# A change to a kernel

A Trainium2 kernel in raw Bass for eight cores. Each change is traced through the code before it is run; then its result is given, and at the end why.

## The inputs

From the reference program:

~~~python
kernel_name = 'mk_seq_postln_d1_jaxref_1024_a810b8'
def setup_inputs(seed: int = 0):
    np.random.seed(seed)
    _w = jnp.asarray
    def _L0_attn_setup():
        import jax, jax.numpy as jnp
        import numpy as np
        D_MODEL = 1024
        NUM_HEADS = 16
        B, S = (1, 4096)
        key = jax.random.key(seed)
        kx, kq, kk, kv, ko = jax.random.split(key, 5)
        std = (1.0 / D_MODEL) ** 0.5
        def trunc(k):
            return std * jax.random.truncated_normal(k, -3.0, 3.0, (D_MODEL, D_MODEL), dtype=jnp.float32)
        return {'x': jax.random.normal(kx, (B, S, D_MODEL), dtype=jnp.float32), 'W_Q': trunc(kq), 'W_K': trunc(kk), 'W_V': trunc(kv), 'W_O': trunc(ko)}
    _L0_attn_in = _L0_attn_setup()
    def _L0_ffn_setup():
        import jax, jax.numpy as jnp
        import numpy as np
        DIM = 1024
        HID = 2816
        E = 8
        TOP_K = 2
        EPS = 1e-06
        def _rmsnorm(x, w):
            var = jnp.mean(jnp.square(x), axis=-1, keepdims=True)
            return x * jax.lax.rsqrt(var + EPS) * w
        key = jax.random.key(seed)
        ks = jax.random.split(key, 5)
        x = jax.random.normal(ks[0], (4, 2048, DIM), dtype=jnp.float32)
        norm_weight = jnp.ones((DIM,), dtype=jnp.float32)
        router_weight = jax.random.normal(ks[1], (E, DIM), dtype=jnp.float32) * 0.02
        gate_up_weight = jax.random.normal(ks[2], (E, 2 * HID, DIM), dtype=jnp.float32) * (0.02 / np.sqrt(E))
        down_weight = jax.random.normal(ks[3], (E, DIM, HID), dtype=jnp.float32) * (0.02 / np.sqrt(E))
        residual_alpha = jnp.float32(1.0)
        return {'x': x, 'norm_weight': norm_weight, 'router_weight': router_weight, 'gate_up_weight': gate_up_weight, 'down_weight': down_weight, 'residual_alpha': residual_alpha}
    _L0_ffn_in = _L0_ffn_setup()
    _d = {
        "L0_attn_x": _L0_attn_in["x"],
        "L0_attn_W_Q": _L0_attn_in["W_Q"],
        "L0_attn_W_K": _L0_attn_in["W_K"],
        "L0_attn_W_V": _L0_attn_in["W_V"],
        "L0_attn_W_O": _L0_attn_in["W_O"],
        "L0_ffn_norm_weight": _L0_ffn_in["norm_weight"],
        "L0_ffn_router_weight": _L0_ffn_in["router_weight"],
        "L0_ffn_gate_up_weight": _L0_ffn_in["gate_up_weight"],
        "L0_ffn_down_weight": _L0_ffn_in["down_weight"],
        "L0_ffn_residual_alpha": _L0_ffn_in["residual_alpha"],
    }
    _x0 = _d["L0_attn_x"]
    _d["L0_attn_x"] = jax.random.normal(jax.random.fold_in(jax.random.key(seed), 1), (4, 4096, 1024), dtype=_x0.dtype)
    del _x0
    return _d
~~~

## The kernel

This version passes the check below. Parts that the changes do not touch are left out, as marked.

~~~python
import numpy as np
import concourse.bass as bass
import concourse.mybir as mybir
from concourse.bass_utils import run_bass_kernel_spmd
F32 = mybir.dt.float32
BF16 = mybir.dt.bfloat16
I32 = mybir.dt.int32
AF = mybir.ActivationFunctionType
ALU = mybir.AluOpType
AX = mybir.AxisListType
D = 1024
S = 4096
B = 4
HID = 2816
E = 8
TOK = 2048
HC = HID // 128
NT = TOK // 128
def steps_of(s):
    full = [[(c, 0, 512, 0)] for c in range(8 * s + 1)] + [[(8 * s + 4, 0, 512, 0)]]
    return full + [[(8 * s + 1, 128, 384, 0)], [(8 * s + 5, 128, 384, 0)],
                   [(8 * s + 2, 256, 256, 0), (8 * s + 6, 256, 256, 256)],
                   [(8 * s + 3, 384, 128, 0), (8 * s + 7, 384, 128, 128)]]
STEPS = [(s, k, p) for s in range(4) for k, p in enumerate(steps_of(s))]
NST = len(STEPS)
S0 = [sum(len(steps_of(x)) for x in range(s)) for s in range(5)]
NPAIR = 8
SHIFT = 36.0
LAST_ROW = {False: ("R", 7), True: ("R", 11)}
UNITS_AT = {
    (0, 4): [("K", 0)],
    (1, 4): [("K", 1)], (1, 6): [("K", 2)], (1, 8): [("K", 3)], (1, 10): [("K", 4)], (1, 12): [("K", 5)],
    (2, 4): [("K", 6)], (2, 5): [("R", 0)], (2, 6): [("K", 7)], (2, 7): [("R", 1)], (2, 8): [("Q", 0)], (2, 9): [("R", 2)],
    (2, 10): [("Q", 1)], (2, 11): [("R", 3)], (2, 12): [("Q", 2)], (2, 13): [("R", 4)], (2, 14): [("Q", 3)], (2, 15): [("R", 5)],
    (2, 16): [("V", 0)], (2, 17): [("R", 6)], (2, 18): [("R", 7)], (2, 19): [("V", 1)], (2, 21): [("V", 2)],
    (3, 4): [("R", 8)], (3, 5): [("V", 3)], (3, 6): [("R", 9)], (3, 8): [("R", 10)], (3, 9): [("V", 4)], (3, 10): [("R", 11)],
    (3, 13): [("V", 5)], (3, 14): [("B", 0)], (3, 17): [("V", 6)], (3, 21): [("V", 7)],
}
LN_STEPS = {1: (7, 9, 11, 13), 2: (8, 12, 16, 20), 3: (8, 12, 16, 20)}
WO_STEPS = {1: (4, 5, 6, 7, 8, 9, 10, 11), 2: (4, 6, 8, 10, 12, 14, 16, 18), 3: (4, 6, 8, 10, 12, 14, 16, 18)}
TR_STEPS = {5: 0, 7: 1, 9: 2, 11: 3, 13: 4, 15: 5, 17: 6, 19: 7}
LG_STEPS = {9: 0, 13: 1, 17: 2, 20: 3}
TAIL = [("W", 0, 24), ("T", 0, 16), ("W", 0, 25), ("T", 0, 17), ("W", 0, 26), ("W", 0, 27), ("L", 0, 8), ("T", 0, 18), ("N", 0, 12),
        ("T", 0, 19), ("W", 0, 28), ("W", 0, 29), ("L", 0, 9), ("T", 0, 20), ("N", 0, 13), ("T", 0, 21), ("W", 0, 30), ("W", 0, 31),
        ("L", 0, 10), ("T", 0, 22), ("N", 0, 14), ("T", 0, 23), ("T", 0, 24), ("L", 0, 11), ("T", 0, 25), ("N", 0, 15)] + [
            ("T", 0, 26), ("L", 0, 12), ("T", 0, 27), ("T", 0, 28), ("L", 0, 13), ("T", 0, 29), ("T", 0, 30), ("L", 0, 14), ("T", 0, 31), ("L", 0, 15)]
def units_at(j, s, k):
    if j < NPAIR - 1:
        return [(u, j + 1, 8 * (j % 2) + i if u == "V" else i) for u, i in UNITS_AT.get((s, k), [])
                if u != "V" or j < NPAIR - 2]
    out = []
    if s > 0 and k in WO_STEPS[s]:
        out.append(("W", 0, 8 * (s - 1) + WO_STEPS[s].index(k)))
    if s > 1 and k in TR_STEPS:
        out.append(("T", 0, 8 * (s - 2) + TR_STEPS[k]))
    if s > 1 and k in LG_STEPS:
        out.append(("L", 0, 4 * (s - 2) + LG_STEPS[k]))
    return out
def first_units():
    out = []
    for hw in range(8):
        out.append(("K", 0, hw))
        if hw % 2 == 0:
            out.append(("Q", 0, hw // 2))
        out += [("V", 0, 2 * hw), ("V", 0, 2 * hw + 1), ("R", 0, hw)]
        if hw % 2 == 0:
            out.append(("R", 0, 8 + hw // 2))
    return out + [("B", 0, 0)]
UNO = {}
UEND = []
for u_ in first_units():
    UNO[u_] = len(UNO)
NFIRST = len(UNO)
for j_ in range(NPAIR):
    for s_, k_, _ in STEPS:
        for u_ in units_at(j_, s_, k_):
            UNO[u_] = len(UNO)
        if k_ == S0[s_ + 1] - S0[s_] - 1:
            UEND.append(len(UNO))
for u_ in TAIL:
    if u_[0] != "N":
        UNO[u_] = len(UNO)
NUNIT = len(UNO)
ROWS = [u for u in UNO if u[0] == "R"]
ROWNO = {u: i for i, u in enumerate(ROWS)}
def token_index(half):
    return np.concatenate([np.arange(128) + 128 * (8 * w + 2 * i + half) for w in range(4) for i in range(4)])
NBIG, NSML = 8, 7
TILES = [(512 * i, 512) for i in range(NBIG)] + [(512 * NBIG + 256 * i, 256) for i in range(NSML)]
SLOTS = 512 * NBIG + 256 * NSML
ROWS0 = [sum(n // 128 for _, n in TILES[:i]) for i in range(len(TILES) + 1)]
RG = 18
RW = 28
NEV = 3
TURN_AT = [6, 10, 14, 18]
STG = [hc for hc in range(HC) if hc % 11 not in (1, 3, 5, 7, 9)]
NSTG = len(STG)
C_IOTA, C_TIE, C_THR, C_HC, C_LOW, C_ID2 = 0, 8, 16, 32, 54, 118
NCST = 120
def build_nc():
    nc = bass.Bass("TRN2", target_bir_lowering=False)
    xw = nc.dram_tensor("xw", [8 * 128, 8 * 512], F32, kind="ExternalInput").ap()
    xo = nc.dram_tensor("xo", [TOK, D], F32, kind="ExternalInput").ap()
    wqk = nc.dram_tensor("wqk", [8 * 128, 2 * D], F32, kind="ExternalInput").ap()
    wv = nc.dram_tensor("wv", [4 * 128, 8 * 256], F32, kind="ExternalInput").ap()
    wo = nc.dram_tensor("wo", [128, 8 * D], F32, kind="ExternalInput").ap()
    am = nc.dram_tensor("am", [128, 256], F32, kind="ExternalInput").ap()
    rtt = nc.dram_tensor("rtt", [128, 8 * E], F32, kind="ExternalInput").ap()
    nwt = nc.dram_tensor("nwt", [128, 8], F32, kind="ExternalInput").ap()
    idn = nc.dram_tensor("idn", [128, 128], F32, kind="ExternalInput").ap()
    blk = nc.dram_tensor("blk", [128, 2], F32, kind="ExternalInput").ap()
    nwb = nc.dram_tensor("nwb", [128, D], F32, kind="ExternalInput").ap()
    alb = nc.dram_tensor("alb", [128, 1], F32, kind="ExternalInput").ap()
    wgu = nc.dram_tensor("wgu", [E * HID, 2 * D], F32, kind="ExternalInput").ap()
    wdn = nc.dram_tensor("wdn", [E * HID, D], F32, kind="ExternalInput").ap()
    cst = nc.dram_tensor("cst", [128, NCST], F32, kind="ExternalInput").ap()
    tri = nc.dram_tensor("tri", [128, 256], F32, kind="ExternalInput").ap()
    xres = nc.dram_tensor("xres", [TOK, D], F32, kind="Internal").ap()
    xs = nc.dram_tensor("xs", [SLOTS, D], BF16, kind="Internal").ap()
    wgub = nc.dram_tensor("wgub", [E * NSTG * 128, 2 * D], BF16, kind="Internal").ap()
    wdnb = nc.dram_tensor("wdnb", [E * NSTG * 128, D], BF16, kind="Internal").ap()
    ys = nc.dram_tensor("ys", [SLOTS, D], F32, kind="Internal").ap()
    out = nc.dram_tensor("out", [TOK, D], F32, kind="ExternalOutput").ap()
    cur = [(nc.sbuf_base + 63) // 64 * 64]
    def place(name, shape, dt):
        off = (cur[0] + 63) // 64 * 64
        cur[0] = off + int(np.prod(shape[1:])) * (2 if dt == BF16 else 4)
        assert cur[0] <= nc.sbuf_top, name
        return nc.alloc_sbuf_tensor_at(name, shape, dt, offset=off).ap()
    def place_at(name, shape, dt, off):
        assert off + int(np.prod(shape[1:])) * (2 if dt == BF16 else 4) <= nc.sbuf_top, name
        return nc.alloc_sbuf_tensor_at(name, shape, dt, offset=off).ap()
    smalls = place("smalls", [128, 8], F32)
    stat = place("stat", [128, 10 * NT], F32)
    lgs = place("lgs", [128, NT * E], F32)
    cs = place("cs", [128, NCST], F32)
    trib = place("trib", [128, 256], BF16)
    alsb = place("alsb", [128, 1], F32)
    mbf = place("mbf", [128, NT * E], BF16)
    rs = [place(f"rs{i}", [128, 64], F32) for i in range(12)]
    pos1 = place("pos1", [128, NT], I32)
    pos2 = place("pos2", [128, NT], I32)
    widx = place("widx", [128, 15 * HC], I32)
    idb = place("idb", [128, 128], BF16)
    widxs = place("widxs", [128, 15 * NSTG], I32)
    zt = place("zt", [128, 256], BF16)
    cw1 = place("cw1", [128, NT], F32)
    cw2 = place("cw2", [128, NT], F32)
    amb = place("amb", [128, 256], BF16)
    blkb = place("blkb", [128, 2], BF16)
    ones2 = place("ones2", [2, 128], F32)
    wrt = place("wrt", [128, 8 * E], F32)
    nwtb = place("nwtb", [128, 8], F32)
    kqm = place("kqm", [2, 16], F32)
    bnd = [place(f"bnd{i}", [128, 4], F32) for i in range(2)]
    oY = (cur[0] + 63) // 64 * 64
    xsb = place("xsb", [128, 8 * 4096], BF16)
    y_sb = place("y_sb", [128, 8 * TOK], BF16)
    oK = (cur[0] + 63) // 64 * 64
    kT, qT, vv = [], [], []
    for i in range(2):
        kT.append(place(f"kT{i}", [128, S], BF16))
        qT.append(place(f"qT{i}", [128, TOK], BF16))
        vv.append(place(f"vv{i}", [128, 32 * 384], BF16))
    pt = [place(f"pt{i}", [128, 1024], BF16) for i in range(3)]
    oW = (cur[0] + 63) // 64 * 64
    wqkb = [place(f"wqkb{i}", [128, 2 * D], BF16) for i in range(2)]
    wvb = [place(f"wvb{i}", [128, 8 * 256], BF16) for i in range(2)]
    sq = [place(f"sq{i}", [128, 512], BF16) for i in range(2)]
    oL = (cur[0] + 63) // 64 * 64
    lnS = place("lnS", [128, 512], F32)
    rden = place("rden", [128, 512], F32)
    endA = cur[0]
    cur[0] = oY
    wob = place("wob", [128, 8 * D], BF16)
    xh = [place(f"xh{i}", [128, D], F32) for i in range(8)]
    xot = [place(f"xot{i}", [128, D], F32) for i in range(2)]
    nwsb = place("nwsb", [128, D], F32)
    ident = place("ident", [128, 128], F32)
    assert cur[0] <= oY + 8 * 4096 * 2
    ntok = place_at("ntok", [128, NT * D], BF16, oK)
    rw = [place_at(f"rw{i}", [128, NT * E], F32, oL + 512 * i) for i in range(8)]
    xhT = [place_at(f"xhT{i}", [128, D], F32, oW + 4096 * i) for i in range(2)]
    sqd1 = place_at("sqd1", [128, D], BF16, oW + 16384)
    cur[0] = oY
    xt = [place(f"xt{i}", [128, 8 * 512], BF16) for i in range(2)]
    hid = place("hid", [128, HC * 512], BF16)
    oG = (cur[0] + 63) // 64 * 64
    gu = [place(f"gu{i}", [128, 2 * D], BF16) for i in range(RG)]
# ... lines 190 to 200 left out
    sc = [nc.alloc_psum_tensor(f"sc{i}", [128, 1024], F32).ap() for i in range(2)]
    pa = [nc.alloc_psum_tensor(f"pa{i}", [128, 1024], F32).ap() for i in range(2)]
    pb = [t[:, h * 512:(h + 1) * 512] for t in sc + pa for h in range(2)]
    turned = pb[7].bitcast(BF16)
    def vones(buf, c, hh):
        o = c * 384 + hh // 2 * 192 + hh % 2 * 64
        return vv[buf][:, o:o + 128]
    def sem(name):
        return nc.alloc_semaphore(name=name)
# ... lines 210 to 215 left out
    l_rt = sem("l_rt")
    l_wot = sem("l_wot")
    l_nw = sem("l_nw")
    l_al = sem("l_al")
# ... lines 220 to 235 left out
    l_out = [sem(f"l_out{i}") for i in range(2)]
    p_u1 = sem("p_u1")
    p_qk = sem("p_qk")
    p_pv = sem("p_pv")
    p_rank = sem("p_rank")
    p_tr = sem("p_tr")
# ... lines 242 to 280 left out
    NQK = NPAIR * NST
    ST = [stat[:, i * NT:(i + 1) * NT] for i in range(10)]
    sA, sB, nmean, ssq, lnv, rstd, msq, lnm, r2s = ST[:9]
    def col(a, tt):
        return a[:, tt:tt + 1]
    def masked_no(n):
        j, i = n // NST, n % NST
        s, k, _ = STEPS[i]
        d = max(0, k - 8 * s + 1)
        return 32 * j + 8 * s + (0, 1, 2, 3, 4, 6, 8)[d]
    def unit_bank(slot, u):
        return pb[4 + 2 * ((slot + 1) % 2) + u % 2]
    def tensor_program(e):
        def unit(slot, key):
            kind, j, i = key
            u = UNO[key]
            o = unit_bank(slot, u)
            if u >= 2:
# ... lines 299 to 301 left out
            if kind == "K" or kind == "Q":
                hw = i if kind == "K" else 2 * i
                c0 = D if kind == "K" else 0
                e.wait_ge(l_wqk[j % 2], 16 * (j // 2 + 1))
                e.wait_ge(l_x[hw], 16)
# ... lines 307 to 309 left out
            elif kind == "V":
                g = j // 2 if j == 0 else (j + 1) // 2
                e.wait_ge(l_wv[g % 2], 16 * (g // 2 + 1))
                e.wait_ge(l_x[i // 2], 16)
# ... lines 314 to 335 left out
            elif kind == "L":
                e.wait_ge(v_u1, UNO[("T", 0, 2 * i + 1)] + 1)
                for dc in range(8):
                    m = e.matmul(o[:, 0:E], xhT[i % 2][:, dc * 128:(dc + 1) * 128], wrt[:, dc * E:(dc + 1) * E],
                                 start=(dc == 0), stop=(dc == 7))
            else:
                tt, half = i // 2, i % 2
                if i == 0:
                    e.wait_ge(l_wot, 16)
                if i % 8 == 0:
                    e.wait_ge(v_y, 2 * (4 * 7 + tt // 4 + 1))
                for ic in range(8):
                    m = e.matmul(o[:, :], y_sb[:, ic * TOK + tt * 128:ic * TOK + (tt + 1) * 128],
                                 wob[:, ic * D + half * 512:ic * D + half * 512 + 512], start=(ic == 0), stop=(ic == 7))
            m.then_inc(p_u1, 1)
        def scores(n):
            j, i = n // NST, n % NST
            s, k, parts = STEPS[i]
            if n >= 2:
                e.wait_ge(a_exp, n - 1)
            if i == 0:
                e.wait_ge(v_u1, max(UNO[("K", j, 7)], UNO[("Q", j, 3)]) + 1)
            for x, (c, q0, w, c0) in enumerate(parts):
                for hh in range(2):
# ... lines 360 to 363 left out
        def values(n):
            j, i = n // NST, n % NST
            s, k, parts = STEPS[i]
            slot = 4 * j + s
# ... lines 368 to 370 left out
            if k == 0:
                e.wait_ge(v_u1, UEND[slot - 1] if slot > 0 else NFIRST)
                if slot >= 2:
                    e.wait_ge(v_y, 2 * (slot - 1))
            last = i + 1 == S0[s + 1]
            for x, (c, q0, w, c0) in enumerate(parts):
                for hh in range(2):
                    m = e.matmul(pa[slot % 2][:, hh * 512 + q0:hh * 512 + 512], vones(j // 2 % 2, c, 2 * (j % 2) + hh),
                                 pt[n % 3][:, hh * 512 + c0:hh * 512 + c0 + w], start=(k == 0 and x == 0),
                                 stop=(last and x == len(parts) - 1))
            m.then_inc(p_pv, 1)
        e.wait_ge(v_const, 1)
        for key in first_units():
            unit(-1, key)
        scores(0)
        for n in range(NQK):
            j, i = n // NST, n % NST
            s, k, _ = STEPS[i]
            if n + 1 < NQK:
                scores(n + 1)
            for key in units_at(j, s, k):
                unit(4 * j + s, key)
            if n > 0:
                values(n - 1)
        values(NQK - 1)
        e.wait_ge(a_exp, NQK)
        for key in TAIL:
            if key[0] != "N":
# ... lines 399 to 403 left out
        def turn(r):
            e.wait_ge(l_row[r % 4], 16 * (r // 4 + 1))
            if r > 0:
                e.wait_ge(v_xt, r)
            for dc in range(8):
                m = e.transpose(turned[:, dc * 128:(dc + 1) * 128], xrow[r % 4][:, dc * 128:(dc + 1) * 128], idb[:, :])
            m.then_inc(p_tr, 1)
# ... lines 411 to 414 left out
        dn = 0
        for i, (base, n) in enumerate(TILES):
            x = xt[i % 2]
            e.wait_ge(v_xt, ROWS0[i + 1])
            for hc in range(HC):
                g = HC * i + hc
                e.wait_ge(l_gu[g % RG], 16 * (g // RG + 1))
                if g >= 2:
# ... lines 423 to 432 left out
                m.then_inc(p_u, 1)
                if i + 1 < len(TILES) and hc in TURN_AT[0:TILES[i + 1][1] // 128]:
                    turn(ROWS0[i + 1] + TURN_AT.index(hc))
            for tq in range(n // 128):
                for half in range(2):
                    if dn >= 3:
                        e.wait_ge(v_ev, dn - 2)
                    for hc in range(HC):
                        w = HC * i + hc
                        if tq == 0 and half == 0:
                            e.wait_ge(l_wd[w % RW], 16 * (w // RW + 1))
                            e.wait_ge(v_hid, w + 1)
                        m = e.matmul(pb[4 + dn % 3][:, :], hid[:, hc * 512 + tq * 128:hc * 512 + (tq + 1) * 128],
                                     wd[w % RW][:, half * 512:half * 512 + 512], start=(hc == 0), stop=(hc == HC - 1))
                    m.then_inc(p_d, 1)
                    dn += 1
    def scalar_program(e):
        def bound(j):
            b = bnd[j % 2]
            e.wait_ge(v_bm, j + 1)
            e.activation(b[:, 1:2], b[:, 0:1], AF.Ln, bias=smalls[:, 2:3]).then_inc(a_bl, 1)
            e.wait_ge(a_bl, j + 1)
            e.activation(b[:, 2:3], b[:, 1:2], AF.Exp, scale=0.5).then_inc(a_bd, 1)
        def denominator(slot):
            e.wait_ge(p_pv, slot // 4 * NST + S0[slot % 4 + 1])
            if slot >= 1:
                e.wait_ge(a_rl, slot)
            e.activation(lnS[0:64, :], pa[slot % 2][64:128, 0:512], AF.Ln).then_inc(a_lnl, 1)
            e.activation(lnS[64:128, :], pa[slot % 2][0:64, 512:1024], AF.Ln).then_inc(a_lnl, 1)
            e.wait_ge(a_lnl, 2 * slot + 2)
            if slot >= 1:
                e.wait_ge(v_y, 2 * slot)
            e.activation(rden[:, :], lnS[:, :], AF.Exp, scale=-1.0).then_inc(a_rl, 1)
# ... lines 466 to 478 left out
        bound(0)
        for n in range(NQK):
            j, i = n // NST, n % NST
            s, k, parts = STEPS[i]
            w = sum(p[2] for p in parts)
            e.wait_ge(p_qk, n + 1)
            if n >= 3:
                e.wait_ge(p_pv, n - 2)
            if i == 0:
                e.wait_ge(v_bound, j + 1)
            e.activation(pt[n % 3].rearrange("p (h q) -> p h q", h=2)[:, :, 0:w],
                         sc[n % 2].rearrange("p (h q) -> p h q", h=2)[:, :, 0:w], AF.Exp, scale=0.125,
                         bias=bnd[j % 2][:, 3:4]).then_inc(a_exp, 1)
            if k == 1 and n > 1:
                denominator(4 * j + s - 1)
            if (s, k) == (3, 17) and j < NPAIR - 1:
                bound(j + 1)
            if j == NPAIR - 1 and s > 0 and k in LN_STEPS[s]:
                moments(4 * (s - 1) + LN_STEPS[s].index(k))
        denominator(4 * NPAIR - 1)
        for tt in range(12, 16):
            moments(tt)
        n = 2 * NT
        e.wait_ge(v_lg, 1)
        e.activation(rw[1][:, :], rw[0][:, :], AF.Exp).then_inc(a_ue, 1)
        for i, (base, nn) in enumerate(TILES):
            for hc in range(HC):
                g = HC * i + hc
                e.wait_ge(p_g, g + 1)
                if g >= 2:
# ... lines 509 to 527 left out
    def vector_program(e):
        steps = [0]
        def step(op):
            steps[0] += 1
            op.then_inc(v_step, 1)
            e.wait_ge(v_step, steps[0])
# ... lines 534 to 542 left out
        def unit(slot, key):
            kind, j, i = key
            u = UNO[key]
            o = unit_bank(slot, u)
            e.wait_ge(p_u1, u + 1)
            if kind == "K":
                if j >= 2:
                    e.wait_ge(p_qk, (j - 1) * NST)
                e.tensor_copy(kT[j % 2][:, i * 512:(i + 1) * 512], o[:, :]).then_inc(v_u1, 1)
            elif kind == "Q":
                if j >= 2:
                    e.wait_ge(p_qk, (j - 1) * NST)
                e.tensor_copy(qT[j % 2][:, i * 512:(i + 1) * 512], o[:, :]).then_inc(v_u1, 1)
            elif kind == "V":
                g = j // 2 if j == 0 else (j + 1) // 2
                if g >= 2:
                    e.wait_ge(p_pv, 2 * (g - 1) * NST)
                e.tensor_copy(vv[g % 2][:, 2 * i * 384:(2 * i + 2) * 384].rearrange("p (c a w) -> p c a w", c=4, a=3)[:, :, 0:3:2, :],
                              o.rearrange("p (c a w) -> p c a w", c=4, a=2)).then_inc(v_u1, 1)
            elif kind == "R":
                if i == 0 and j > 0:
                    e.wait_ge(p_u1, UNO[("B", j - 1, 0)] + 1)
                e.tensor_reduce(kqm[:, i:i + 1], o[0:2, :], axis=AX.X, op=ALU.max).then_inc(v_u1, 1)
                if (kind, i) == LAST_ROW[j > 0]:
# ... lines 567 to 571 left out
            elif kind == "B":
                if j >= 2:
                    e.wait_ge(a_exp, (j - 1) * NST)
                e.tensor_reduce(bnd[j % 2][:, 0:1], o[:, 0:2], axis=AX.X, op=ALU.max).then_inc(v_u1, 1)
                e.engine_nop().then_inc(v_bm, 1)
            elif kind == "T":
                tt, half = i // 2, i % 2
                if tt >= 2:
                    e.wait_ge(p_u1, UNO[("L", 0, tt - 2)] + 1)
                e.tensor_copy(xhT[tt % 2][:, half * 512:half * 512 + 512], o[:, :]).then_inc(v_u1, 1)
            elif kind == "L":
                e.wait_ge(a_rstd, 2 * i + 2)
                e.tensor_scalar(lgs[:, i * E:(i + 1) * E], o[:, 0:E], col(r2s, i), None, ALU.mult).then_inc(v_u1, 1)
            else:
                tt, half = i // 2, i % 2
                if half == 0:
                    e.wait_ge(l_xo[tt % 2], 16 * (tt // 2 + 1))
                    if tt >= 8:
                        e.wait_ge(l_xres, 16 * (tt - 7))
                        e.wait_ge(p_u1, UNO[("T", 0, 2 * (tt - 8) + 1)] + 1)
                e.scalar_tensor_tensor(xh[tt % 8][:, half * 512:half * 512 + 512], o[:, :], 1.0,
                                       xot[tt % 2][:, half * 512:half * 512 + 512], ALU.mult, ALU.add,
                                       accum_out=col(sA if half == 0 else sB, tt)).then_inc(v_u1, 1)
                if half == 1:
                    e.wait_ge(v_u1, u + 1)
                    step(e.tensor_scalar(col(nmean, tt), col(sA, tt), col(sB, tt), -1.0 / D, ALU.add, ALU.mult))
                    e.engine_nop().then_inc(v_z1, 1)
        def minus_bound(j):
            e.wait_ge(a_bd, j + 1)
            e.tensor_scalar(bnd[j % 2][:, 3:4], bnd[j % 2][:, 2:3], -0.125, SHIFT, ALU.mult, ALU.add).then_inc(v_bound, 1)
        def weighted(slot):
            j, s = slot // 4, slot % 4
            e.wait_ge(a_rl, slot + 1)
            for hh in range(2):
                e.tensor_tensor(y_sb[hh * 64:(hh + 1) * 64, j * TOK + s * 512:j * TOK + (s + 1) * 512],
                                pa[slot % 2][hh * 64:(hh + 1) * 64, hh * 512:(hh + 1) * 512],
                                rden[hh * 64:(hh + 1) * 64, :], ALU.mult).then_inc(v_y, 1)
        def normed(tt):
            e.wait_ge(a_rstd, 2 * tt + 1)
            e.tensor_scalar(col(msq, tt), col(ssq, tt), col(rstd, tt), col(rstd, tt), ALU.mult, ALU.mult).then_inc(v_var, 1)
            e.tensor_scalar(xh[tt % 8][:, :], xh[tt % 8][:, :], col(nmean, tt), col(rstd, tt), ALU.add, ALU.mult).then_inc(v_xh, 1)
            e.wait_ge(a_rstd, 2 * tt + 2)
            e.wait_ge(v_xh, tt + 1)
            e.scalar_tensor_tensor(ntok[:, tt * D:(tt + 1) * D], xh[tt % 8][:, :], col(r2s, tt), nwsb[:, :],
                                   ALU.mult, ALU.mult).then_inc(v_ntok, 1)
# ... lines 617 to 620 left out
        e.wait_ge(l_am, 16)
        for n in range(NQK):
            j, i = n // NST, n % NST
            s, k, parts = STEPS[i]
            slot = 4 * j + s
            for x, (c, q0, w, c0) in enumerate(parts):
                if k >= 8 * s:
                    m0 = 0 if c % 8 < 4 else 128
                    e.wait_ge(a_exp, n + 1)
                    p3 = pt[n % 3].rearrange("p (h q) -> p h q", h=2)[:, :, c0:c0 + 128]
                    e.tensor_tensor(p3, p3, amb[:, m0:m0 + 128].unsqueeze(1).to_broadcast([128, 2, 128]), ALU.mult).then_inc(v_msk, 1)
            for key in units_at(j, s, k):
                unit(slot, key)
            if k == 2 and n > 2:
                weighted(slot - 1)
            if (s, k) == (3, 19) and j < NPAIR - 1:
                minus_bound(j + 1)
            if j == NPAIR - 1 and s == 0 and k == 3:
                e.wait_ge(l_nw, 16)
                e.wait_ge(l_rt, 32)
                for dc in range(8):
                    e.tensor_scalar(wrt[:, dc * E:(dc + 1) * E], wrt[:, dc * E:(dc + 1) * E], nwtb[:, dc:dc + 1], None, ALU.mult)
            if j == NPAIR - 1 and s > 0 and k in LN_STEPS[s]:
                normed(4 * (s - 1) + LN_STEPS[s].index(k))
        weighted(4 * NPAIR - 1)
        for key in TAIL:
            if key[0] == "N":
                normed(key[2])
            else:
                unit(32, key)
        e.wait_ge(v_u1, NUNIT)
        e.wait_ge(l_al, 16)
        step(e.tensor_scalar(alsb[:, :], alsb[:, :], -0.5, 2.0, ALU.max, ALU.min))
        step(e.tensor_scalar_mul(alsb[:, :], alsb[:, :], 0.5))
        def t3(a):
            return a.rearrange("p (t e) -> p t e", e=E)
        def over_e(a):
            return a.unsqueeze(2).to_broadcast([128, NT, E])
        def over_t(a):
            return a.unsqueeze(1).to_broadcast([128, NT, E])
        iota = cs[:, C_IOTA:C_IOTA + E]
        c16 = [rs[i][:, 0:NT] for i in range(8)]
# ... lines 663 to 668 left out
        step(e.scalar_tensor_tensor(t3(cand), t3(eq), -1000.0, over_t(iota), ALU.mult, ALU.add))
        step(e.tensor_reduce(c16[1], t3(cand), axis=AX.X, op=ALU.min))
        step(e.tensor_tensor(t3(mk1), t3(cand), over_e(c16[1]), ALU.is_equal))
        step(e.scalar_tensor_tensor(pp2[:, :], mk1[:, :], -2.0, u[:, :], ALU.mult, ALU.add))
        step(e.tensor_reduce(c16[2], t3(pp2), axis=AX.X, op=ALU.max))
        step(e.tensor_tensor(t3(eq), t3(pp2), over_e(c16[2]), ALU.is_equal))
        step(e.scalar_tensor_tensor(t3(cand), t3(eq), -1000.0, over_t(iota), ALU.mult, ALU.add))
        step(e.tensor_reduce(c16[3], t3(cand), axis=AX.X, op=ALU.min))
        step(e.tensor_tensor(t3(mk2), t3(cand), over_e(c16[3]), ALU.is_equal))
        e.tensor_tensor(mbf[:, :], mk1[:, :], mk2[:, :], ALU.add).then_inc(v_m, 1)
# ... lines 679 to 688 left out
        for d in (1, 2, 4, 8):
            e.tensor_copy(nxt[:, 0:d * E], cur_[:, 0:d * E])
            step(e.tensor_tensor(nxt[:, d * E:], cur_[:, d * E:], cur_[:, 0:(NT - d) * E], ALU.add))
            cur_, nxt = nxt, (sb if nxt is sa else sa)
        step(e.tensor_tensor(rank[:, :], rank[:, :], cur_[:, :], ALU.add))
        step(e.tensor_tensor(rank[:, :], rank[:, :], tot[:, :], ALU.subtract))
        cnt = cur_[:, (NT - 1) * E:NT * E]
        def s8(i):
            return rs[i][:, 0:E]
        full, rem, key, tmp, give, cf, sm, cum = [s8(i) for i in range(8)]
        lim, dif = s8(8), s8(9)
# ... lines 700 to 729 left out
        step(e.tensor_reduce(tex[:, 8:15], rw[7][:, 64:120].rearrange("p (a b) -> p a b", a=7), axis=AX.X, op=ALU.add))
        step(e.tensor_scalar(tex[:, 8:15], tex[:, 8:15], 7.0, None, ALU.min))
        step(e.scalar_tensor_tensor(widxs.rearrange("p (a b) -> p a b", a=15), tex.unsqueeze(2).to_broadcast([128, 15, NSTG]), float(NSTG * 128),
                                    cs[:, C_HC:C_HC + NSTG].unsqueeze(1).to_broadcast([128, 15, NSTG]), ALU.mult, ALU.add))
        e.scalar_tensor_tensor(widx.rearrange("p (a b) -> p a b", a=15), tex.unsqueeze(2).to_broadcast([128, 15, HC]), float(HID),
                               cs[:, C_HC:C_HC + HC].unsqueeze(1).to_broadcast([128, 15, HC]), ALU.mult, ALU.add).then_inc(v_idx, 1)
        step(e.tensor_tensor(tmp, cum, sm, ALU.subtract))
        step(e.tensor_scalar(tmp, tmp, 256.0, 512.0 * NBIG, ALU.mult, ALU.add))
        step(e.tensor_tensor(tmp, tmp, lim, ALU.subtract))
        step(e.tensor_tensor(dif, tmp, key, ALU.subtract))
# ... lines 740 to 748 left out
        step(e.tensor_copy(pos1[:, :], rs[0][:, 0:NT]))
        e.tensor_copy(pos2[:, :], rs[1][:, 0:NT]).then_inc(v_pos, 1)
        def turned_out(i, tq):
            n = TILES[i][1]
            e.wait_ge(p_tr, ROWS0[i] + tq + 1)
            if i >= 2:
                e.wait_ge(p_u, HC * (i - 1))
            e.tensor_copy(xt[i % 2][:, 0:8 * n].rearrange("p (c t) -> p c t", c=8)[:, :, tq * 128:(tq + 1) * 128],
                          turned.rearrange("p (c t) -> p c t", c=8)).then_inc(v_xt, 1)
        for tq in range(4):
            turned_out(0, tq)
        dn = 0
        for i, (base, n) in enumerate(TILES):
            for hc in range(HC):
                g = HC * i + hc
                e.wait_ge(a_sil, g + 1)
                e.wait_ge(p_u, g + 1)
                if i > 0 and hc == 0:
                    e.wait_ge(p_d, 2 * ROWS0[i])
                e.tensor_mul(hid[:, hc * 512:hc * 512 + n], sil[g % 2][:, 0:n], pb[2 + g % 2][:, 0:n]).then_inc(v_hid, 1)
                if i + 1 < len(TILES) and hc in TURN_AT[0:TILES[i + 1][1] // 128]:
                    turned_out(i + 1, TURN_AT.index(hc))
            for tq in range(n // 128):
                for half in range(2):
                    r = dn // 2
                    e.wait_ge(p_d, dn + 1)
                    if half == 0 and r >= NEV:
                        e.wait_ge(l_ys[r % NEV], 16 * (r // NEV))
                    e.tensor_copy(ev[r % NEV][:, half * 512:half * 512 + 512], pb[4 + dn % 3][:, :]).then_inc(v_ev, 1)
                    dn += 1
        def shift(tt):
            k = tt % 3
            e.wait_ge(a_rstd, 2 * NT + tt + 1)
            e.tensor_tensor(rs[4][:, k:k + 1], rs[0][:, 2 * k:2 * k + 1], rs[3][:, k:k + 1], ALU.mult).then_inc(v_rstd, 1)
        for tt in range(NT):
            k = tt % 3
            e.wait_ge(l_xr[k], 16 * (tt // 3 + 1))
            e.wait_ge(l_y1[k], 16 * (tt // 3 + 1))
            if tt >= 3:
                e.wait_ge(a_out, tt - 2)
            step(e.scalar_tensor_tensor(zb[k][:, :], y1[k][:, :], cw1[:, tt:tt + 1], xr[k][:, :], ALU.mult, ALU.add))
            e.wait_ge(l_y2[k], 16 * (tt // 3 + 1))
            step(e.scalar_tensor_tensor(zb[k][:, :], y2[k][:, :], cw2[:, tt:tt + 1], zb[k][:, :], ALU.mult, ALU.add,
                                        accum_out=rs[5][:, k:k + 1]))
            e.engine_nop().then_inc(v_z, 1)
            e.tensor_scalar(rs[0][:, 2 * k:2 * k + 1], rs[5][:, k:k + 1], -1.0 / D, None, ALU.mult).then_inc(v_mean, 1)
            if tt >= 1:
                shift(tt - 1)
        shift(NT - 1)
    def gpsimd_program(e):
        def load_wqk(j):
            e.dma_start(out=wqkb[j % 2][:, :], in_=wqk[j * 128:(j + 1) * 128, :]).then_inc(l_wqk[j % 2], 16)
        def load_wv(g):
            e.dma_start(out=wvb[g % 2][:, :], in_=wv[g * 128:(g + 1) * 128, :]).then_inc(l_wv[g % 2], 16)
        def load_x(hw):
            e.dma_start(out=xsb[:, hw * 4096:(hw + 1) * 4096], in_=xw[hw * 128:(hw + 1) * 128, :]).then_inc(l_x[hw], 16)
        def stage(i):
            ex, k, part = i // (2 * NSTG), i // 2 % NSTG, i % 2
            r0, r1 = (ex * HC + STG[k]) * 128, (ex * NSTG + k) * 128
            if part == 0:
                e.dma_start(out=wgub[r1:r1 + 128, :], in_=wgu[r0:r0 + 128, :]).then_inc(l_stg, 16)
            else:
                e.dma_start(out=wdnb[r1:r1 + 128, :], in_=wdn[r0:r0 + 128, :]).then_inc(l_stg, 16)
        load_wqk(0)
        load_x(0)
        load_wv(0)
        load_x(1)
        e.dma_start(out=blkb[:, :], in_=blk[:, :]).then_inc(l_blk, 16)
        for hw in range(2, 8):
            load_x(hw)
        e.dma_start(out=amb[:, :], in_=am[:, :]).then_inc(l_am, 16)
        e.dma_start(out=trib[:, :], in_=tri[:, :]).then_inc(l_tri, 16)
        e.dma_start(out=idb[:, :], in_=idn[:, :]).then_inc(l_idb, 16)
        load_wqk(1)
        load_wv(1)
        def square(key):
            _, j, i = key
            r = ROWNO[key]
            src = UNO[("K", j, i)] if i < 8 else UNO[("Q", j, i - 8)]
            e.wait_ge(v_u1, src + 1)
            if r >= 2:
                e.wait_ge(p_u1, UNO[ROWS[r - 2]] + 1)
            t = kT[j % 2][:, i * 512:(i + 1) * 512] if i < 8 else qT[j % 2][:, (i - 8) * 512:(i - 7) * 512]
            e.tensor_tensor(sq[r % 2][:, :], t, t, ALU.mult).then_inc(g_sq, 1)
        for key in ROWS[0:12]:
            square(key)
        staged = 0
        for n in range(NQK):
            j, i = n // NST, n % NST
            s, k, _ = STEPS[i]
            if staged < 2 * E * NSTG and n % 2 == 1:
                e.wait_ge(p_pv, n)
                stage(staged)
                staged += 1
            for kind, jn, i in units_at(j, s, k):
                if kind == "K" or kind == "Q":
                    square(("R", jn, i if kind == "K" else 8 + i))
                if (kind, i) == ("Q", 3) and jn <= NPAIR - 2:
                    load_wqk(jn + 1)
                    if jn % 2 == 0 and jn + 2 <= 6:
                        e.wait_ge(p_u1, UNO[("V", jn - 2, 15)] + 1)
                        load_wv(jn // 2 + 1)
        e.wait_ge(p_u1, UNO[("K", 7, 7)] + 1)
        e.wait_ge(p_u1, UNO[("Q", 7, 3)] + 1)
        e.dma_start(out=wob.rearrange("p (c n) -> p c n", c=8), in_=wo.rearrange("p (c n) -> p c n", c=8)).then_inc(l_wot, 16)
        e.wait_ge(v_idx, 1)
        e.wait_ge(l_xres, 16 * NT)
        def rows_of(g, table, staged):
            i, hc = g // HC, g % HC
            if hc in STG:
                k = NSTG * i + STG.index(hc)
                return staged, widxs[:, k:k + 1]
            return table, widx[:, g:g + 1]
        def load_gu(g):
            if g >= RG:
                e.wait_ge(p_u, g - RG + 1)
            table, rows = rows_of(g, wgu, wgub)
            e.indirect_dma_start(out=gu[g % RG][:, :], out_offset=None, in_=table,
                                 in_offset=bass.IndirectOffsetOnAxis(ap=rows, axis=0)).then_inc(l_gu[g % RG], 16)
        def load_wd(w):
            if w >= RW:
                i = (w - RW) // HC
                e.wait_ge(p_d, 2 * ROWS0[i + 1])
            table, rows = rows_of(w, wdn, wdnb)
            e.indirect_dma_start(out=wd[w % RW][:, :], out_offset=None, in_=table,
                                 in_offset=bass.IndirectOffsetOnAxis(ap=rows, axis=0)).then_inc(l_wd[w % RW], 16)
        e.wait_ge(v_pos, 1)
        e.wait_ge(l_zero, 16)
        for tt in range(NT):
            for pos in (pos1, pos2):
                e.indirect_dma_start(out=xs, out_offset=bass.IndirectOffsetOnAxis(ap=pos[:, tt:tt + 1], axis=0),
                                     in_=ntok[:, tt * D:(tt + 1) * D], in_offset=None).then_inc(l_sc, 16)
        e.wait_ge(l_sc, 16 * 2 * NT)
        e.wait_ge(l_stg, 16 * 2 * E * NSTG)
        NG = HC * len(TILES)
        w = 0
        for g in range(NG):
            load_gu(g)
            while w < NG and w <= g - HC // 2:
                load_wd(w)
                w += 1
        while w < NG:
            load_wd(w)
            w += 1
        for k in range(NEV):
            e.wait_ge(l_ys[k], 16 * len(range(k, ROWS0[-1], NEV)))
        for tt in range(NT):
            if tt >= 3:
                e.wait_ge(v_z, tt - 2)
            e.indirect_dma_start(out=y1[tt % 3][:, :], out_offset=None, in_=ys,
                                 in_offset=bass.IndirectOffsetOnAxis(ap=pos1[:, tt:tt + 1], axis=0)).then_inc(l_y1[tt % 3], 16)
            e.indirect_dma_start(out=y2[tt % 3][:, :], out_offset=None, in_=ys,
                                 in_offset=bass.IndirectOffsetOnAxis(ap=pos2[:, tt:tt + 1], axis=0)).then_inc(l_y2[tt % 3], 16)
    def sync_program(e):
        e.dma_start(out=cs[:, :], in_=cst[:, :]).then_inc(l_cst, 16)
        e.wait_ge(v_const, 1)
        e.wait_ge(l_x[7], 16)
        e.dma_start(out=xs.rearrange("(p r) (a b) -> p (r a) b", p=128, b=256),
                    in_=zt.unsqueeze(1).to_broadcast([128, SLOTS // 128 * 4, 256])).then_inc(l_zero, 16)
        e.dma_start(out=alsb[:, :], in_=alb[:, :]).then_inc(l_al, 16)
        e.dma_start(out=wrt[:, :], in_=rtt[:, :]).then_inc(l_rt, 16)
        e.dma_start(out=nwtb[:, :], in_=nwt[:, :]).then_inc(l_rt, 16)
        e.wait_ge(p_u1, UNO[("K", 7, 7)] + 1)
        e.wait_ge(p_u1, UNO[("Q", 7, 3)] + 1)
        e.dma_start(out=nwsb[:, :], in_=nwb[:, :]).then_inc(l_nw, 16)
        e.dma_start(out=ident[:, :], in_=idn[:, :]).then_inc(l_idn, 16)
        for i in range(2):
            e.dma_start(out=xot[i][:, :], in_=xo[i * 128:(i + 1) * 128, :]).then_inc(l_xo[i], 16)
        for tt in range(NT):
            if tt + 2 < NT:
                e.wait_ge(v_z1, tt + 1)
                e.dma_start(out=xot[tt % 2][:, :], in_=xo[(tt + 2) * 128:(tt + 3) * 128, :]).then_inc(l_xo[tt % 2], 16)
            e.wait_ge(v_xh, tt + 1)
            e.dma_start(out=xres[tt * 128:(tt + 1) * 128, :], in_=xh[tt % 8][:, :]).then_inc(l_xres, 16)
        def load_rows(i):
            base, n = TILES[i]
            for tq in range(n // 128):
                r = ROWS0[i] + tq
                if r >= 4:
                    e.wait_ge(p_tr, r - 3)
                e.dma_start(out=xrow[r % 4][:, :], in_=xs[base + tq * 128:base + (tq + 1) * 128, :]).then_inc(l_row[r % 4], 16)
        e.wait_ge(l_sc, 16 * 2 * NT)
        e.wait_ge(l_xres, 16 * NT)
        load_rows(0)
        load_rows(1)
        for i, (base, n) in enumerate(TILES):
            if i + 2 < len(TILES):
                load_rows(i + 2)
            for tq in range(n // 128):
                r = ROWS0[i] + tq
                e.wait_ge(v_ev, 2 * (r + 1))
                e.dma_start(out=ys[base + tq * 128:base + (tq + 1) * 128, :], in_=ev[r % NEV][:, :]).then_inc(l_ys[r % NEV], 16)
        e.wait_ge(p_u, HC * len(TILES))
        for tt in range(NT + 2):
            if tt < NT:
                if tt >= 3:
                    e.wait_ge(v_z, tt - 2)
                e.dma_start(out=xr[tt % 3][:, :], in_=xres[tt * 128:(tt + 1) * 128, :]).then_inc(l_xr[tt % 3], 16)
            if tt >= 2:
                o = tt - 2
                e.wait_ge(a_out, o + 1)
                e.dma_start(out=out[o * 128:(o + 1) * 128, :], in_=outsb[o % 2][:, :]).then_inc(l_out[o % 2], 16)
        e.wait_ge(l_out[0], 16 * 8)
        e.wait_ge(l_out[1], 16 * 8)
    with nc.Block() as block:
        @block.sync
        def _(e):
            sync_program(e)
        @block.gpsimd
        def _(e):
            gpsimd_program(e)
        @block.vector
        def _(e):
            vector_program(e)
        @block.scalar
        def _(e):
            scalar_program(e)
        @block.tensor
        def _(e):
            tensor_program(e)
    return nc
def kernel(L0_attn_x, L0_attn_W_Q, L0_attn_W_K, L0_attn_W_V, L0_attn_W_O,
           L0_ffn_norm_weight, L0_ffn_router_weight, L0_ffn_gate_up_weight,
# ... lines 972 to 975 left out
    wv = np.ascontiguousarray(np.asarray(L0_attn_W_V, np.float32).reshape(4, 256, 8, 128).transpose(0, 3, 2, 1)).reshape(4 * 128, 8 * 256)
    wo = np.ascontiguousarray(np.asarray(L0_attn_W_O, np.float32).reshape(D, 8, 128).transpose(2, 1, 0)).reshape(128, 8 * D)
    rtt = np.ascontiguousarray(np.asarray(L0_ffn_router_weight, np.float32).reshape(E, 8, 128).transpose(2, 1, 0)).reshape(128, 8 * E)
    nwt = np.ascontiguousarray(np.asarray(L0_ffn_norm_weight, np.float32).reshape(8, 128).T)
# ... lines 980 to 982 left out
    alb = np.ascontiguousarray(np.broadcast_to(np.asarray(L0_ffn_residual_alpha, np.float32).reshape(1, 1), (128, 1)))
    g6 = np.asarray(L0_ffn_gate_up_weight, np.float32).reshape(E, 2, HC, 128, 8, 128)
    wgu = np.ascontiguousarray(g6.transpose(0, 2, 5, 1, 4, 3)).reshape(E * HID, 2 * D)
    wdn = np.ascontiguousarray(np.asarray(L0_ffn_down_weight, np.float32).transpose(0, 2, 1)).reshape(E * HID, D)
# ... lines 987 to 989 left out
    cst[:, C_THR:C_THR + 8] = np.arange(8)
    cst[:, C_HC:C_HC + HC] = np.arange(HC) * 128 + np.arange(128)[:, None]
    cst[:, C_LOW:C_LOW + 64] = np.tril(np.ones((E, E))).reshape(1, 64)
    cst[0:2, C_ID2:C_ID2 + 2] = np.eye(2)
# ... lines 994 to 997 left out
    for c in range(8):
# ... lines 999 to 1003 left out
        in_maps.append({
            "xw": xw, "xo": np.ascontiguousarray(x[b][own]), "wqk": wqk, "wv": wv, "wo": wo, "am": am,
            "rtt": rtt, "nwt": nwt, "idn": idn, "blk": blk,
            "nwb": nwb, "alb": alb, "wgu": wgu, "wdn": wdn, "cst": cst, "tri": tri,
# ... lines 1008 to 1010 left out
    for c in range(8):
        outp[c // 2, token_index(c % 2)] = res.results[c]["out"]
    return outp
~~~

## The check

Each version is built for the chip and then run in the instruction-level simulator with its race detector on. The run must end, and the outputs must be finite and agree with the reference within bounds. A version can fail by a data race, a semaphore race, a deadlock, NaN or inf, wrong values, a read of memory that it has not written, or a refusal by the build. The simulator fills memory that was never written with NaN and refuses most reads of bytes that still belong to an earlier tile.

## Change 1, to the kernel above

~~~diff
--- before.py
+++ after.py
@@ -86,14 +86,15 @@
 def token_index(half):
     return np.concatenate([np.arange(128) + 128 * (8 * w + 2 * i + half) for w in range(4) for i in range(4)])
 NBIG, NSML = 8, 7
-TILES = [(512 * i, 512) for i in range(NBIG)] + [(512 * NBIG + 256 * i, 256) for i in range(NSML)]
+ORDER = [0] + [t for i in range(NSML) for t in (i + 1, NBIG + i)]
+TILES = [(512 * t, 512) if t < NBIG else (512 * NBIG + 256 * (t - NBIG), 256) for t in ORDER]
 SLOTS = 512 * NBIG + 256 * NSML
 ROWS0 = [sum(n // 128 for _, n in TILES[:i]) for i in range(len(TILES) + 1)]
 RG = 18
 RW = 28
 NEV = 3
 TURN_AT = [6, 10, 14, 18]
-STG = [hc for hc in range(HC) if hc % 11 not in (1, 3, 5, 7, 9)]
+STG = [hc for hc in range(HC) if hc not in (1, 5, 9, 13, 16, 20)]
 NSTG = len(STG)
 C_IOTA, C_TIE, C_THR, C_HC, C_LOW, C_ID2 = 0, 8, 16, 32, 54, 118
 NCST = 120
@@ -836,8 +837,9 @@
         for n in range(NQK):
             j, i = n // NST, n % NST
             s, k, _ = STEPS[i]
-            if staged < 2 * E * NSTG and n % 2 == 1:
-                e.wait_ge(p_pv, n)
+            while staged < min((n + 1) * 2 * E * NSTG // (NQK - 24), 2 * E * NSTG):
+                if n > 0:
+                    e.wait_ge(p_pv, n)
                 stage(staged)
                 staged += 1
             for kind, jn, i in units_at(j, s, k):
@@ -856,9 +858,10 @@
         def rows_of(g, table, staged):
             i, hc = g // HC, g % HC
             if hc in STG:
-                k = NSTG * i + STG.index(hc)
+                k = NSTG * ORDER[i] + STG.index(hc)
                 return staged, widxs[:, k:k + 1]
-            return table, widx[:, g:g + 1]
+            k = HC * ORDER[i] + hc
+            return table, widx[:, k:k + 1]
         def load_gu(g):
             if g >= RG:
                 e.wait_ge(p_u, g - RG + 1)
~~~

### Trace

1. The hunks, in order.
 - Hunk 1a: `ORDER` is new and `TILES` is permuted by it. This touches `ROWS0`, the positions i in the FFN loops, `xt[i % 2]`, `xrow`, `l_row`, `p_tr`, `v_xt`, and the `xs`/`ys` row bases.
 - Hunk 1b: `STG` changes, so `NSTG` changes. This touches `widxs`, `wgub`, `wdnb`, the `cs` slice and the `l_stg` total.
 - Hunk 2: the staging pace in `gpsimd_program`. A `while` over (n + 1) replaces the odd-n `if`, and the wait is on `p_pv`.
 - Hunk 3: `rows_of` indexes `widxs` and `widx` through `ORDER[i]`.

2. `ORDER` by hand: [0, 1, 8, 2, 9, 3, 10, 4, 11, 5, 12, 6, 13, 7, 14], which is fifteen distinct values. `TILES` starts (0, 512), (512, 512), (4096, 256), (1024, 512), and ends (3584, 512), (5632, 256). Total rows are 8·4 + 7·2 = 46, so `ROWS0[-1]` and `SLOTS` = 5888 are as before. Rows of `xs` and `ys` go by `base`, which still names the slot range of its tile.

3. Does the mix of 4-row and 2-row tiles break the row ring? `load_rows(i + 2)` waits `p_tr, r - 3`, at most `ROWS0[i + 3] - 4`. Where tile i+2 has 4 rows, that is `ROWS0[i + 2]`, meaning all rows of tile i+1 are turned. The tensor queue turns those during the gate pass of tile i. That pass needs no `ys` store of tile i, so sync reaches those stores afterwards. Where tile i+2 has 2 rows the demand is two rows lower than `ROWS0[i + 2]`. `TURN_AT[0:TILES[i + 1][1] // 128]` is used alike on tensor and vector, so `p_tr` and `v_xt` step together. The ring closes on these waits.

4. Is `xt[i % 2]` overwritten early? `turned_out` waits `e.wait_ge(p_u, HC * (i - 1))`, which covers the 22 up passes of tile i-2, whatever its width. `hid` is held by `e.wait_ge(p_d, 2 * ROWS0[i])`, and `load_wd` by `2 * ROWS0[i + 1]`. All of these count positions, and `ROWS0` is by position. Closed.

5. `STG` drops 6 of 22 values, so `NSTG` = 16 (12 before). `widxs` grows by 15·4·4 = 240 bytes per partition. Staging writes row `(ex * NSTG + k) * 128`, and the index is `tex * NSTG*128 + cs[C_HC + k]`, where that constant is k·128 + p. These agree. `tex` is by original tile number (columns 8:15 are the small tiles), and `NSTG * ORDER[i]` and `HC * ORDER[i] + hc` select that number. Hunk 3 is consistent with hunk 1.

6. Hunk 2: counts. `steps_of(s)` has 8s + 6 entries, that is 6, 14, 22, 30, so `S0` = [0, 6, 20, 42, 72], `NST` = 72 and `NQK` = 576. The target is (n + 1)·256 // 552, since 2·8·16 = 256.
 - n = 0, 1: targets 0 and 0, nothing staged.
 - n = 2: 768 // 552 = 1, wait `p_pv` >= 2, one stage.
 - n = 275: 276·256 // 552 = 128, one more stage after `p_pv` >= 275.
 - n = 551: 256, the last stage, after `p_pv` >= 551.
 All 256 are issued, so the later `l_stg` wait for 16·256 has the right total. The old pace issued 192 stages at odd n, the last at n = 383.

7. What does `p_pv` >= n require? The tensor loop at n does `scores(n + 1)`, then the units of n, then `values(n - 1)`, whose last matmul increments `p_pv`. So `p_pv` reaches n only after the units of iteration n. The question is whether a unit of some n <= 551 needs something gpsimd issues later than that wait.

8. Pairs j < 7 first. "R" units need `square`, which gpsimd issues at the iteration of the matching "K" or "Q". K 7 sits at (2, 6) and R 7 at (2, 18); Q 3 at (2, 14) and R 11 at (3, 10). The square for an R precedes, in gpsimd order, any staging wait of the R's own iteration. `load_wqk(jn + 1)` is issued at ("Q", 3), before the next pair's K. No cycle shows there in the printed lines.

9. Pair j = 7 spans n = 504 to 575. `units_at` gives, for s = 1, k = 4 (`WO_STEPS[1]` starts with 4), the unit ("W", 0, 0). Its n is 504 + 6 + 4 = 514. In `unit` the W branch has `if i == 0: e.wait_ge(l_wot, 16)`. Who raises `l_wot`? The `wob` load, `.then_inc(l_wot, 16)`, stands in `gpsimd_program` after the whole `for n in range(NQK)` loop. The sync program, printed whole, does not raise it.

10. The gpsimd loop around that n:
 - n = 512: 513·256 = 131328, // 552 = 237.
 - n = 513: 131584 // 552 = 238, so a stage waits `p_pv` >= 513.
 - n = 514: 131840 // 552 = 238, nothing new.
 - n = 515: 132096 // 552 = 239, so a stage waits `p_pv` >= 515.
 On tensor, iteration 513 ends with `values(512)`, which brings `p_pv` to 513. Iteration 514 issues `scores(515)` and then halts at `l_wot` >= 16. `values(513)` and `values(514)` come after that unit on the same queue, so `p_pv` stays at 513.

11. Closing the circle: gpsimd at n = 515 waits for 515, tensor at 514 waits for `l_wot`, and the `wob` load is behind gpsimd's loop. The Trainium skill's architecture page says each engine has its own instruction stream and they synchronize only through semaphores, so nothing lets the `wob` load overtake a wait in front of it on that stream. Could another matmul supply the missing `p_pv`? Only `values` increments it in the printed code. With the old pace, gpsimd's last in-loop staging wait was at n = 383, long before 514, and it then ran on to the `wob` load. The new pace keeps such waits until 551. Timing plays no part.

12. Remaining places. `load_wv` and the waits on `UNO[("K", 7, 7)]` precede 514 on tensor, since pair 7's K units run inside pair 6. The first and last `ys` counts use 46 rows. The left-out parts of `scores`, `values`, `scalar_program` and `kernel` do not decide step 10.

13. Weighing: the tile permutation and the index change hold together. The staging pace makes a certain circular wait at n = 514/515, in the attention phase, before any FFN tile runs. No earlier fault was found. The forecast is that the run stops there, tensor on `l_wot` and gpsimd on `p_pv`.

Verdict before the run: it deadlocks (chance of passing: 2 in 100).

### Result

The version deadlocked.

~~~text
DeadlockException: Deadlock detected!
simulate(): machine quiescent with 5 timeline(s) still parked — deadlock:
  Core 0: PE waits for PL, PL waits for PE.
  Core 0: PE is stuck at I-16568 (EventSemaphore, just before kernel.py:349): l_wot (Sem116) is 0 and must be >= 16. PL I-1345 (DMACopy, kernel.py:855) would add 16, but comes 38 instructions after I-1307, where PL is stuck.
  Core 0: PL is stuck at I-1307 (EventSemaphore, just before kernel.py:810): p_pv (Sem195) is 513 and must be >= 515. PE I-16580 (Matmult, kernel.py:379) would add 1, but comes 12 instructions after I-16568, where PE is stuck; 62 more instructions would add to it.
  Core 0: DVE is stuck at I-4737 (EventSemaphore, just before kernel.py:593): p_u1 (Sem193) is 264 and must be >= 265. PE I-16577 (Matmult, kernel.py:349) would add 1, but comes 9 instructions after I-16568, where PE is stuck; 79 more instructions would add to it.
  Core 0: SP is stuck at I-211 (EventSemaphore, just before kernel.py:923): v_z1 (Sem220) is 0 and must be >= 1. DVE I-4745 (ISA, kernel.py:599) would add 1, but comes 8 instructions after I-4737, where DVE is stuck; 15 more instructions would add to it.
  Core 0: ACT is stuck at I-8678 (EventSemaphore, just before kernel.py:490): p_qk (Sem194) is 516 and must be >= 517. PE I-16583 (Matmult, kernel.py:361) would add 1, but comes 15 instructions after I-16568, where PE is stuck; 59 more instructions would add to it.
~~~

## Trying a fix

Steps 9 to 11 found this cycle: PE at `l_wot` >= 16, PL at `p_pv` 513 against 515, the `wob` load behind PL's loop. Staging must finish before `p_pv` 514; ending at pair 7's start does so and keeps the even spread and all 256 stages.

~~~diff
--- before.py
+++ after.py
@@ -838,5 +838,5 @@
             j, i = n // NST, n % NST
             s, k, _ = STEPS[i]
-            while staged < min((n + 1) * 2 * E * NSTG // (NQK - 24), 2 * E * NSTG):
+            while staged < min((n + 1) * 2 * E * NSTG // (NQK - NST), 2 * E * NSTG):
                 if n > 0:
                     e.wait_ge(p_pv, n)
~~~

The divisor becomes 504, so stage 256 is issued at n = 503 after `p_pv` >= 503. Tensor reaches that count without `l_wot`, first needed at n = 514, and gpsimd then runs on to the `wob` load. The `l_stg` total of 4096 stays. The remaining risk is the reordered FFN, never reached by the failed run; its row, weight and `xt` waits count positions and hold in the printed lines, so passing is likely. Chance of passing: 90 in 100.

The patched version passed the check.

The patched version passed, so the earlier halt is gone and the reordered FFN ran through; it was not run on a chip. The patch cures the fault and gives up staging from n = 504 to 551. "Staging must finish before `p_pv` 514" holds only while the `wob` load stays behind the loop; issuing it inside the loop at n = 504, behind its two `p_u1` waits, is another place to mend.

## Why change 1 failed

The deciding rule is the code's queue order, together with the architecture page of the Trainium skill: each engine has its own instruction stream, and engines synchronize only through semaphores. An increment that stands behind a wait on the same stream cannot help to satisfy it. Before the change, staging waits ended at n = 383, so Pool could reach the `wob` load without anything that stands behind tensor's unit at n = 514. A chip would hang too, since an unsatisfiable set of semaphore waits is a hang there.

The trace in hindsight. The forecast was right. Steps 9 to 11 decided it, and the message confirms their numbers. The result bears out step 12's statement that the left-out lines do not decide step 10: they did not prevent the halt. Of steps 2 to 5 the failing run had reached only the staging with the new `STG`; the permuted tiles and the gathers through `ORDER` were not reached. All of these stand in the patched version, which passed.

To carry over. When a change spreads waits through a longer stretch of an engine's in-order loop, find the increments issued after that loop and check that no engine needs one of them before it can satisfy the new waits.
